# A change to a kernel

A Trainium2 kernel in Tile for eight cores. Each change is traced through the code before it is run; then its result is given, and at the end why.

## The reference

~~~python
import numpy as np
import jax
import jax.numpy as jnp
def _softmax(x, axis=-1):
    return jax.nn.softmax(x, axis=axis)
def _gelu(x):
    return jax.nn.gelu(x, approximate=True)
def _silu(x):
    return jax.nn.silu(x)
def _sigmoid(x):
    return jax.nn.sigmoid(x)
def _layernorm(x, axis=-1, eps=1e-05):
    m = jnp.mean(x, axis=axis, keepdims=True)
    v = jnp.var(x, axis=axis, keepdims=True)
    return (x - m) / jnp.sqrt(v + eps)
def _scatter_add(tgt, idx, src, axis=0):
    return tgt.at[idx].add(src)
def _segment_sum(src, seg, n):
    return jax.ops.segment_sum(src, seg, n)
kernel_name = 'mk_xattn_ffn_d1_seqx_r8_38d9ca'
def setup_float32(seed: int=0):
    np.random.seed(seed)
    _w = jnp.asarray
    def _rec_inputs():
        import jax
        import jax.numpy as jnp
        _rk = jax.random.key(0)
        x = -0.0003929 + 0.9999 * jax.random.normal(jax.random.fold_in(_rk, 1), (8, 256, 256), jnp.float32)
        _lenS = 256 - jax.random.randint(jax.random.fold_in(_rk, 7), (8,), 0, max(1, 256 // 4) + 1, jnp.int32)
        _lenS2 = 1601 - jax.random.randint(jax.random.fold_in(_rk, 8), (8,), 0, max(1, 1601 // 4) + 1, jnp.int32)
        _ctx_2048P = jax.random.normal(jax.random.fold_in(_rk, 11), (8, 16, 256), jnp.float32)
        _ctx_2048c = jax.random.dirichlet(jax.random.fold_in(_rk, 511), 0.3 * jnp.ones((16,), jnp.float32), (8, 1601))
        _ctx_2048t = jnp.einsum('bsk,bkd->bsd', _ctx_2048c, _ctx_2048P)
        _ctx_2048t = _ctx_2048t * jax.lax.rsqrt(jnp.mean(jnp.square(_ctx_2048t)) + 1e-12) * 0.953939
        ctx_2048 = -0.000514642 + 1.00011 * (_ctx_2048t + 0.3 * jax.random.normal(jax.random.fold_in(_rk, 611), (8, 1601, 256), jnp.float32))
        return (x, ctx_2048)
    x, ctx_2048 = _rec_inputs()
    def _L0_xattn_setup():
        import jax, jax.numpy as jnp
        import numpy as np
        FEAT = 256
        G = 16
        DG = FEAT // G
        key = jax.random.key(0)
        ks = jax.random.split(key, 8)
        bs, N1, N2 = (2, 512, 64)
        s = 1.0 / np.sqrt(FEAT)
        return {'ref_feat': jax.random.normal(ks[0], (bs, N1, FEAT), jnp.float32), 'sup_feat': jax.random.normal(ks[1], (bs, N2, FEAT), jnp.float32), 'W_fc': jax.random.normal(ks[2], (FEAT, FEAT), jnp.float32) * s, 'b_fc': jnp.zeros((FEAT,), jnp.float32), 'W_q': jax.random.normal(ks[3], (FEAT, FEAT), jnp.float32) * s, 'b_q': jnp.zeros((FEAT,), jnp.float32), 'W_k': jax.random.normal(ks[4], (FEAT, FEAT), jnp.float32) * s, 'b_k': jnp.zeros((FEAT,), jnp.float32), 'W_v': jax.random.normal(ks[5], (FEAT, FEAT, 1, 1), jnp.float32) * 0.01, 'b_v': jnp.zeros((FEAT,), jnp.float32)}
    _L0_xattn_all = _L0_xattn_setup()
    _L0_xattn_in = {k: v for k, v in _L0_xattn_all.items() if k in ('W_fc', 'b_fc', 'W_q', 'b_q', 'W_k', 'b_k', 'W_v', 'b_v')}
    del _L0_xattn_all
    def _L0_ffn_setup():
        import jax, jax.numpy as jnp
        import numpy as np
        H, I, E, K = (256, 512, 8, 2)
        B, S = (1, 256)
        def _silu_mul(gu):
            d = gu.shape[-1] // 2
            return jax.nn.silu(gu[..., :d]) * gu[..., d:]
        key = jax.random.key(0)
        ks = jax.random.split(key, 6)
        w_scale = 0.02
        return {'x': jax.random.normal(ks[0], (B, S, H), jnp.float32), 'gate_w': jax.random.normal(ks[1], (H, E), jnp.float32) * w_scale, 'base_gate_up': jax.random.normal(ks[2], (H, 2 * I), jnp.float32) * w_scale, 'base_down': jax.random.normal(ks[3], (I, H), jnp.float32) * w_scale, 'expert_gate_up': jax.random.normal(ks[4], (E, H, 2 * I), jnp.float32) * w_scale, 'expert_down': jax.random.normal(ks[5], (E, I, H), jnp.float32) * w_scale}
    _L0_ffn_all = _L0_ffn_setup()
    _L0_ffn_in = {k: v for k, v in _L0_ffn_all.items() if k in ('gate_w', 'base_gate_up', 'base_down', 'expert_gate_up', 'expert_down')}
    del _L0_ffn_all
    return {'x': x, 'ctx_2048': ctx_2048, 'L0_xattn_W_fc': _L0_xattn_in['W_fc'], 'L0_xattn_b_fc': _L0_xattn_in['b_fc'], 'L0_xattn_W_q': _L0_xattn_in['W_q'], 'L0_xattn_b_q': _L0_xattn_in['b_q'], 'L0_xattn_W_k': _L0_xattn_in['W_k'], 'L0_xattn_b_k': _L0_xattn_in['b_k'], 'L0_xattn_W_v': _L0_xattn_in['W_v'], 'L0_xattn_b_v': _L0_xattn_in['b_v'], 'L0_ffn_gate_w': _L0_ffn_in['gate_w'], 'L0_ffn_base_gate_up': _L0_ffn_in['base_gate_up'], 'L0_ffn_base_down': _L0_ffn_in['base_down'], 'L0_ffn_expert_gate_up': _L0_ffn_in['expert_gate_up'], 'L0_ffn_expert_down': _L0_ffn_in['expert_down']}
def reference_float32(x, ctx_2048, L0_xattn_W_fc, L0_xattn_b_fc, L0_xattn_W_q, L0_xattn_b_q, L0_xattn_W_k, L0_xattn_b_k, L0_xattn_W_v, L0_xattn_b_v, L0_ffn_gate_w, L0_ffn_base_gate_up, L0_ffn_base_down, L0_ffn_expert_gate_up, L0_ffn_expert_down):
    import jax
    import jax.numpy as jnp
    def _L0_xattn_ref(ref_feat, sup_feat, W_fc, b_fc, W_q, b_q, W_k, b_k, W_v, b_v):
        import jax, jax.numpy as jnp
        import numpy as np
        FEAT = 256
        G = 16
        DG = FEAT // G
        bs, N1, _ = ref_feat.shape
        sup = jax.nn.relu(sup_feat @ W_fc.T + b_fc)
        ref = jax.nn.relu(ref_feat @ W_fc.T + b_fc)
        q = (ref @ W_q.T + b_q).reshape(bs, N1, G, DG)
        k = (sup @ W_k.T + b_k).reshape(bs, -1, G, DG)
        aff = jnp.einsum('bqhd,bkhd->bhqk', q, k) * (1.0 / np.sqrt(DG))
        p = jax.nn.softmax(aff, axis=-1)
        out_h = jnp.einsum('bhqk,bkf->bhqf', p, sup)
        Wv = W_v.reshape(G, DG, FEAT)
        attn = jnp.einsum('bhqf,hjf->bqhj', out_h, Wv).reshape(bs, N1, FEAT) + b_v
        return ref + attn
    def _L0_ffn_ref(x, gate_w, base_gate_up, base_down, expert_gate_up, expert_down):
        import jax, jax.numpy as jnp
        import numpy as np
        H, I, E, K = (256, 512, 8, 2)
        B, S = (1, 256)
        def _silu_mul(gu):
            d = gu.shape[-1] // 2
            return jax.nn.silu(gu[..., :d]) * gu[..., d:]
        base_y = _silu_mul(x @ base_gate_up) @ base_down
        b, s, h = x.shape
        xf = x.reshape(-1, h)
        n = xf.shape[0]
        n_exp = gate_w.shape[1]
        probs = jax.nn.softmax((xf @ gate_w).astype(jnp.float32), axis=-1)
        w, idx = jax.lax.top_k(probs, K)
        w = (w / w.sum(axis=-1, keepdims=True)).astype(x.dtype)
        comb = jnp.zeros((n, n_exp), x.dtype).at[jnp.arange(n)[:, None], idx].add(w)
        out = jnp.zeros_like(xf)
        for e in range(n_exp):
            y = _silu_mul(xf @ expert_gate_up[e]) @ expert_down[e]
            out = out + comb[:, e:e + 1] * y
        return out.reshape(b, s, h) + base_y
    x = x + _L0_xattn_ref(_layernorm(x, axis=-1), ctx_2048, L0_xattn_W_fc, L0_xattn_b_fc, L0_xattn_W_q, L0_xattn_b_q, L0_xattn_W_k, L0_xattn_b_k, L0_xattn_W_v, L0_xattn_b_v)
    x = x + _L0_ffn_ref(_layernorm(x, axis=-1), L0_ffn_gate_w, L0_ffn_base_gate_up, L0_ffn_base_down, L0_ffn_expert_gate_up, L0_ffn_expert_down)
    return x
_drawn_inputs = setup_float32
def setup_float32(seed=0):
    import zlib
    import numpy as np
    out = dict(_drawn_inputs(seed))
    spreads = {'L0_xattn_b_fc': (0.0, 0.1),
     'L0_xattn_b_q': (0.0, 0.8),
     'L0_xattn_b_k': (0.0, 0.8),
     'L0_xattn_b_v': (0.0, 0.1)}
    factors = {'L0_xattn_W_q': 8.0,
     'L0_xattn_W_k': 8.0,
     'L0_ffn_gate_w': 4.73,
     'L0_ffn_base_gate_up': 2.917,
     'L0_ffn_base_down': 2.918,
     'L0_ffn_expert_gate_up': 4.088,
     'L0_ffn_expert_down': 4.101}
    for name, (base, spread) in spreads.items():
        noise = np.random.default_rng([zlib.crc32(name.encode()), seed]).standard_normal(out[name].shape)
        drawn = base * np.exp(spread * noise) if base else spread * noise
        out[name] = jnp.asarray(drawn.astype(out[name].dtype))
    for name, factor in factors.items():
        out[name] = (out[name] * factor).astype(out[name].dtype)
    return out
def setup_inputs():
    return {k: jnp.asarray(v).astype(jnp.bfloat16) for k, v in setup_float32(0).items()}
def reference(**inputs):
    out = reference_float32(**{k: v.astype(jnp.float32) for k, v in inputs.items()})
    return jax.tree.map(lambda v: v.astype(jnp.bfloat16), out)
~~~

## The kernel

This version passes the check below. Lines that stand in the diff are not repeated here, as marked.

~~~python
import concourse.tile as tile
from concourse import bass, mybir
from concourse.masks import make_identity
F32 = mybir.dt.float32
BF = mybir.dt.bfloat16
FH = mybir.dt.float16
I32 = mybir.dt.int32
ACT = mybir.ActivationFunctionType
OP = mybir.AluOpType
AX = mybir.AxisListType
P = 128
NK = 1601
NT = 13
NP = NT * P
CH = [(0, 3), (3, 7), (7, 11), (11, 13)]
NSUB = 384
H = 16
DG = 16
E = 8
MARGIN = 65.0
CORES = ("core_a", "core_b", "hbm")
def input_shard_spec():
    return {"x": (CORES, None, None), "ctx_2048": (CORES, None, None)}
def ktile(j):
    return (j * P, min(P, NK - j * P))
class Kern:
    def __init__(self, tc, ins, outs):
        self.tc, self.nc, self.ins, self.out = tc, tc.nc, ins, outs[0]
    def bank(self, shape, dt):
        return self.ps["m"].tile(shape, dt, name="m")
    def warm(self, n):
        nc = self.nc
# ... lines 33 to 39 stand in the diff
        nc, ins, sb = self.nc, self.ins, self.const
        x, ctx = ins["x"], ins["ctx_2048"]
        row = lambda n: ins[n][:].rearrange("(o f) -> o f", o=1)
        def rows(n, eng, part=1):
            t = sb.tile([part, 256], BF, name=n)
            eng.dma_start(out=t[:], in_=row(n) if part == 1 else row(n).broadcast_to([part, 256]))
            return t
        def w2(n, eng):
            w = sb.tile([P, 2, 256], BF, name=n)
            src = ins["L0_xattn_" + n]
            src = src[:, :, 0, 0] if n == "W_v" else src[:, :]
            eng.dma_start(out=w[:], in_=src.rearrange("(t p) f -> p t f", p=P))
            return w
        self.c, self.w = [], {}
        for a, (j0, j1) in enumerate(CH):
            self.c.append(sb.tile([P, j1 - j0, 256], BF, name=f"c{a}"))
        self.x = sb.tile([P, 2, 256], BF, name="x_sb")
        def cload(a):
            j0, j1 = CH[a]
            full = min(j1 * P, NK) // P - j0
            nc.sync.dma_start(out=self.c[a][:, 0:full, :], in_=ctx[0, j0 * P : (j0 + full) * P].rearrange("(j p) f -> p j f", p=P))
            if (j0 + full) < j1:
                nc.sync.dma_start(out=self.c[a][: NK - (j0 + full) * P, full, :], in_=ctx[0, (j0 + full) * P : NK])
        cload(0)
        self.w["W_fc"] = w2("W_fc", nc.scalar)
        nc.scalar.dma_start(out=self.x[:], in_=x[0].rearrange("(t p) f -> p t f", p=P))
        self.bfr = rows("L0_xattn_b_fc", nc.gpsimd)
        self.bkr = rows("L0_xattn_b_k", nc.gpsimd)
        self.bqr = rows("L0_xattn_b_q", nc.gpsimd)
        self.w["W_k"] = w2("W_k", nc.sync)
        self.w["W_q"] = w2("W_q", nc.scalar)
        cload(1)
        cload(2)
        cload(3)
        self.w["W_v"] = w2("W_v", nc.sync)
        self.bfb = sb.tile([P, 256], BF, name="bfb")
        nc.sync.dma_start(out=self.bfb[:], in_=row("L0_xattn_b_fc").broadcast_to([P, 256]))
        self.bvb = rows("L0_xattn_b_v", nc.sync, P)
        self.gw = sb.tile([64, 4, E], BF, name="gw")
        nc.sync.dma_start(out=self.gw[:], in_=ins["L0_ffn_gate_w"][:, :].rearrange("(c p) e -> p c e", p=64))
        self.wgu, self.wd = [], []
        for e in range(E + 1):
            gu = ins["L0_ffn_base_gate_up"][:, :] if e == 0 else ins["L0_ffn_expert_gate_up"][e - 1]
            dn = ins["L0_ffn_base_down"][:, :] if e == 0 else ins["L0_ffn_expert_down"][e - 1]
            a = sb.tile([P, 4, 512], BF, name=f"wgu{e}")
            for half in range(2):
                nc.sync.dma_start(out=a[64 * half : 64 * half + 64], in_=gu[:, 512 * half : 512 * half + 512].rearrange("(c p) f -> p c f", p=64))
            b = sb.tile([P, 4, 256], BF, name=f"wd{e}")
            nc.sync.dma_start(out=b[:], in_=dn.rearrange("(c p) f -> p c f", p=P))
            self.wgu.append(a)
            self.wd.append(b)
    def consts(self):
        nc, sb = self.nc, self.const
        self.idb = sb.tile([P, P], BF, name="idb")
        make_identity(nc, self.idb[:])
        self.idh = sb.tile([P, P], FH, name="idh")
        nc.gpsimd.tensor_copy(out=self.idh[:], in_=self.idb[:])
        self.one = sb.tile([1, 1], BF, name="one")
        nc.vector.memset(self.one[:], 1.0)
        self.wqT = sb.tile([P, 2, H, 32], BF, name="wqT")
        self.wkT = sb.tile([P, 2, H, 32], BF, name="wkT")
        nc.vector.memzero(self.wkT[:])
        nc.gpsimd.memzero(self.wqT[:])
        self.pm = sb.tile([P, 2], F32, name="pm")
        nc.vector.memset(self.pm[:], 0.0)
        for j in range(4):
            nc.vector.memset(self.pm[32 * j : 32 * j + 32, j % 2 : j % 2 + 1], 0.25)
        self.bpad = sb.tile([1, 2, H, 32], BF, name="bpad")
        nc.vector.memzero(self.bpad[:])
        nc.vector.memset(self.bpad[:, 0, :, 16:17], 1.0)
        self.Mp = sb.tile([P, 2, 4, 320], FH, name="Mp")
        nc.gpsimd.memzero(self.Mp[:])
        self.V = [sb.tile([P, H, 17], FH, name=f"V{j}") for j in range(NT)]
        nc.gpsimd.memset(self.V[NT - 1][:], 0.0)
        for j in range(NT):
            n = min(P, NK - j * P)
            nc.gpsimd.memset(self.V[j][:n, :, 16:17], 1.0)
        self.kT = [sb.tile([P, NP], FH, name=f"kT{g}") for g in range(4)]
        for g in range(4):
            nc.gpsimd.memset(self.kT[g][:, NK:NP], 0.0)
    def wtrans(self, n, dst, padded, eng):
        nc = self.nc
        ps = self.bank([P, 2, 256], BF)
        for ic in range(2):
            for oc in range(2):
                nc.tensor.transpose(ps[:, ic, oc * P : (oc + 1) * P], self.w[n][:, oc, ic * P : (ic + 1) * P], self.idb[:])
        if padded:
            o, i = dst[:].rearrange("p c h d -> p (c h) d")[:, :, 0:16], ps[:].rearrange("p c (h d) -> p (c h) d", d=16)
        else:
            o, i = dst[:], ps[:]
        if eng == "v":
            nc.vector.tensor_copy(out=o, in_=i)
        else:
            nc.scalar.copy(o, i)
    def biascols(self):
        nc, sb = self.nc, self.const
        for k, r in ((0, self.bkr), (1, self.bqr)):
            nc.gpsimd.tensor_copy(out=self.bpad[:, k, :, 0:16], in_=r[:].rearrange("p (h d) -> p h d", d=16))
        ps = self.bank([P, 10], F32)
        for oc in range(2):
            nc.tensor.matmul(ps[:, 8 + oc : 9 + oc], lhsT=self.bfr[:, oc * P : (oc + 1) * P], rhs=self.one[:], start=True, stop=True)
        for k in range(2):
            for g in range(4):
                nc.tensor.matmul(ps[:, k * 4 + g : k * 4 + g + 1], lhsT=self.bpad[:, k, g * 4 : g * 4 + 4, :].rearrange("p h d -> p (h d)"), rhs=self.one[:], start=True, stop=True)
        self.bc = sb.tile([P, 10], F32, name="bc")
        nc.vector.tensor_copy(out=self.bc[:], in_=ps[:])
    def rsqrt(self, v, nm):
        nc, sb = self.nc, self.small
        y = sb.tile([P, 1], F32, name=nm + "y")
# ... lines 149 to 155 stand in the diff
        return y
    def stats(self, src, nm):
        nc, sb = self.nc, self.small
        mv = sb.tile([P, 2], F32, name=nm + "mv")
        st = sb.tile([P, 6], F32, name=nm + "st")
        nc.vector.bn_stats(out=st[:], in_=src)
# ... lines 162 to 187 stand in the diff
        for c in range(2):
            nc.tensor.matmul(ps[:], lhsT=self.wqT[:, c, g * 4 : g * 4 + 4, :].rearrange("p h d -> p (h d)"), rhs=self.refT[:, c, :], start=c == 0, stop=c == 1)
        qs = self.small.tile([P, 256], FH, name="qs")
# ... lines 191 to 233 stand in the diff
        j0, j1 = CH[a]
        k0, n = j0 * P, min(j1 * P, NK) - j0 * P
        ps = self.bank([P, 512], F32)
        for c in range(2):
            nc.tensor.matmul(ps[:, :n], lhsT=self.wkT[:, c, g * 4 : g * 4 + 4, :].rearrange("p h d -> p (h d)"), rhs=self.supT[a][:, c, :n], start=c == 0, stop=c == 1)
        if act:
# ... lines 240 to 259 stand in the diff
            pr = [self.bank([P, 512], F32) for r in range(2)]
            for r in range(2):
                s = slice(64 * r, 64 * r + 64)
                nc.tensor.matmul(pr[r][:, :nsub], lhsT=self.q0[g][s, t, b, :], rhs=self.kT[g][s, :nsub], start=True, stop=True)
# ... lines 264 to 269 stand in the diff
        qb = self.const.tile([P, 2, P], FH, name=f"qb{t}{g}")
        nc.vector.tensor_add(out=qb[:], in0=ps[:], in1=self.q0[g][:, t, :, :])
        self.qb[t, g] = qb
    def unit(self, t, g, j0):
        nc = self.nc
        if j0 == 0:
            self.pt[t, g] = self.work.tile([P, NT, 4, P], BF, name="pt", bufs=3)
        pt, qb = self.pt[t, g], self.qb[t, g]
        nj = min(2, NT - j0)
        ps = self.ps["aff"].tile([P, 2, 2, 256], F32, name="aff")
        for j in range(j0, j0 + nj):
            for r in range(2):
# ... lines 282 to 296 stand in the diff
        nc.vector.tensor_add(out=at[:], in0=at[:], in1=acc[1][:])
        nc.gpsimd.tensor_copy(out=self.S[:, t, g * 4 : g * 4 + 4], in_=at[:, :, 16])
        nc.vector.reciprocal(out=rec[:], in_=at[:, :, 16])
        nc.vector.tensor_mul(out=at[:, :, 0:16], in0=at[:, :, 0:16], in1=rec[:].unsqueeze(2).to_broadcast([P, 4, 16]))
        nc.vector.tensor_add(out=self.x1[t][:, g * 64 : (g + 1) * 64].rearrange("p (h d) -> p h d", d=16), in0=at[:, :, 0:16], in1=self.xr[t][:, g * 64 : (g + 1) * 64].rearrange("p (h d) -> p h d", d=16))
    def norm2(self, t):
        nc = self.nc
        mv = self.stats(self.x1[t][:], f"l2{t}")
# ... lines 305 to 323 stand in the diff
        nc.vector.tensor_scalar(out=nm[:], in0=m8[:, 0:1], scalar1=-1.0, scalar2=None, op0=OP.mult)
        ex = sb.tile([P, E], F32, name=f"ex{t}")
        nc.scalar.activation(ex[:], lg[:], ACT.Exp, bias=nm[:])
        cm = sb.tile([P, E], F32, name=f"cm{t}")
        sm = sb.tile([P, 1], F32, name=f"sm{t}")
        nc.vector.scalar_tensor_tensor(out=cm[:], in0=lg[:], scalar=m8[:, 1:2], in1=ex[:], op0=OP.is_ge, op1=OP.mult, accum_out=sm[:])
# ... lines 330 to 349 stand in the diff
        ac = self.work.tile([P, 4, P], BF, name="ac", bufs=3)
        nc.scalar.activation(th[:], gp, ACT.Tanh, scale=0.5)
        if t == 0:
            nc.vector.tensor_copy(out=us[:], in_=up)
        else:
            nc.scalar.copy(us[:], up)
        nc.vector.scalar_tensor_tensor(out=a[:], in0=th[:], scalar=1.0, in1=gp, op0=OP.add, op1=OP.mult)
        (nc.gpsimd if t == 0 else nc.vector).tensor_mul(out=ac[:], in0=a[:], in1=us[:])
# ... lines 358 to 461 stand in the diff
~~~

## The check

Each version is built for the chip and then run in the instruction-level simulator with its race detector on. The run must end, and the outputs must be finite and agree with the reference within bounds. A version can fail by a data race, a semaphore race, a deadlock, NaN or inf, wrong values, a read of memory that it has not written, or a refusal by the build. The simulator fills memory that was never written with NaN and refuses most reads of bytes that still belong to an earlier tile. Tile gives a tile its slot at its first write; tiles of one tag take their slots in the order in which the code first writes them, while other ready work may be reordered; a deadlock over slots is found when the kernel is built.

## Change 1, to the kernel above

~~~diff
--- before.py
+++ after.py
@@ -33,7 +33,7 @@
         z = self.const.tile([P, 512], BF, name="zeros")
         nc.vector.memset(z[:], 0.0)
         ps = self.bank([P, 512], F32)
-        nc.scalar.activation(z[:, 0:1], z[:, 1:2], ACT.Exp)
+        nc.scalar.activation(self.const.tile([P, 1], BF, name="first")[:], z[:, 1:2], ACT.Exp)
         for _ in range(n):
             nc.tensor.matmul(ps[:], lhsT=z[:, 0:P], rhs=z[:], start=True, stop=True)
     def load(self):
@@ -149,7 +149,7 @@
         t = sb.tile([P, 1], F32, name=nm + "t")
         nc.vector.tensor_single_scalar(out=t[:].bitcast(I32), in_=v.bitcast(I32), scalar=1, op=OP.logical_shift_right)
         nc.vector.tensor_scalar(out=y[:].bitcast(I32), in0=t[:].bitcast(I32), scalar1=-1.0, scalar2=1597463007.0, op0=OP.mult, op1=OP.add)
-        for _ in range(2):
+        for _ in range(3):
             nc.vector.scalar_tensor_tensor(out=t[:], in0=y[:], scalar=v, in1=y[:], op0=OP.mult, op1=OP.mult)
             nc.vector.tensor_scalar(out=t[:], in0=t[:], scalar1=-0.5, scalar2=1.5, op0=OP.mult, op1=OP.add)
             nc.vector.tensor_mul(out=y[:], in0=y[:], in1=t[:])
@@ -162,26 +162,35 @@
         nc.vector.bn_aggr(out=mv[:], in_=st[:])
         nc.vector.tensor_scalar(out=mv[:, 1:2], in0=mv[:, 1:2], scalar1=1e-5, scalar2=None, op0=OP.add)
         return mv
-    def query(self):
-        nc, sb = self.nc, self.const
-        r = sb.tile([P, 2, 256], FH, name="r")
+    def norm1(self):
+        nc = self.nc
+        self.r = self.const.tile([P, 2, 256], FH, name="r")
         mvs = [self.stats(self.x[:, t, :], f"l1{t}") for t in range(2)]
         for t in range(2):
             y = self.rsqrt(mvs[t][:, 1:2], f"r1{t}")
-            nc.vector.tensor_scalar(out=r[:, t, :], in0=self.x[:, t, :], scalar1=mvs[t][:, 0:1], scalar2=y[:, 0:1], op0=OP.subtract, op1=OP.mult)
+            nc.vector.tensor_scalar(out=self.r[:, t, :], in0=self.x[:, t, :], scalar1=mvs[t][:, 0:1], scalar2=y[:, 0:1], op0=OP.subtract, op1=OP.mult)
+    def rtrans(self):
+        nc = self.nc
         ps = self.bank([P, 2, 256], FH)
         for c in range(2):
             for t in range(2):
-                nc.tensor.transpose(ps[:, c, t * P : (t + 1) * P], r[:, t, c * P : (c + 1) * P], self.idh[:])
-        rT = sb.tile([P, 2, 256], FH, name="rT")
-        nc.vector.tensor_copy(out=rT[:], in_=ps[:])
-        refT = sb.tile([P, 2, 256], FH, name="refT")
+                nc.tensor.transpose(ps[:, c, t * P : (t + 1) * P], self.r[:, t, c * P : (c + 1) * P], self.idh[:])
+        self.rT = self.const.tile([P, 2, 256], FH, name="rT")
+        nc.vector.tensor_copy(out=self.rT[:], in_=ps[:])
+    def refs(self):
+        nc = self.nc
+        self.refT = self.const.tile([P, 2, 256], FH, name="refT")
         for oc in range(2):
             ps = self.bank([P, 256], F32)
             for ic in range(2):
-                nc.tensor.matmul(ps[:], lhsT=self.wfT[:, ic, oc * P : (oc + 1) * P], rhs=rT[:, ic, :], start=ic == 0, stop=ic == 1)
-            nc.scalar.activation(refT[:, oc, :], ps[:], ACT.Relu, bias=self.bc[:, 8 + oc : 9 + oc])
-        self.rT, self.refT = rT, refT
+                nc.tensor.matmul(ps[:], lhsT=self.wfT[:, ic, oc * P : (oc + 1) * P], rhs=self.rT[:, ic, :], start=ic == 0, stop=ic == 1)
+            self.relu("av"[oc], self.refT[:, oc, :], ps[:], oc)
+    def relu(self, eng, out, in_, oc):
+        nc = self.nc
+        if eng == "a":
+            nc.scalar.activation(out, in_, ACT.Relu, bias=self.bc[:, 8 + oc : 9 + oc])
+        else:
+            nc.vector.tensor_scalar(out=out, in0=in_, scalar1=self.bc[:, 8 + oc : 9 + oc], scalar2=0.0, op0=OP.add, op1=OP.max)
     def qgroup(self, g):
         nc = self.nc
         ps = self.bank([P, 256], F32)
@@ -191,43 +200,45 @@
         nc.vector.tensor_scalar(out=qs[:], in0=ps[:], scalar1=self.bc[:, 4 + g : 5 + g], scalar2=None, op0=OP.add)
         q = self.const.tile([P, 2, 2, P], FH, name=f"q0{g}")
         for b in range(2):
-            eng = nc.vector if g == 0 else nc.gpsimd
-            eng.tensor_scalar(out=q[:, :, b, :], in0=qs[:].rearrange("p (t q) -> p t q", t=2), scalar1=self.pm[:, b : b + 1], scalar2=None, op0=OP.mult)
+            nc.vector.tensor_scalar(out=q[:, :, b, :], in0=qs[:].rearrange("p (t q) -> p t q", t=2), scalar1=self.pm[:, b : b + 1], scalar2=None, op0=OP.mult)
         self.q0.append(q)
-    def residual(self):
+    def residual(self, t):
         nc, sb = self.nc, self.const
-        self.xr = []
-        for t in range(2):
-            ps = self.bank([P, 256], F32)
-            for c in range(2):
-                nc.tensor.matmul(ps[:], lhsT=self.rT[:, c, t * P : (t + 1) * P], rhs=self.wfT[:, c, :], start=c == 0, stop=c == 1)
-            xb = sb.tile([P, 256], F32, name=f"xb{t}")
-            nc.gpsimd.tensor_add(out=xb[:], in0=self.x[:, t, :], in1=self.bvb[:])
-            xr = sb.tile([P, 256], F32, name=f"xr{t}")
-            nc.vector.tensor_add(out=xr[:], in0=ps[:], in1=self.bfb[:])
-            nc.vector.scalar_tensor_tensor(out=xr[:], in0=xr[:], scalar=0.0, in1=xb[:], op0=OP.max, op1=OP.add)
-            self.xr.append(xr)
-    def sup(self, a):
-        nc, sb = self.nc, self.const
+        ps = self.bank([P, 256], F32)
+        for c in range(2):
+            nc.tensor.matmul(ps[:], lhsT=self.rT[:, c, t * P : (t + 1) * P], rhs=self.wfT[:, c, :], start=c == 0, stop=c == 1)
+        xb = sb.tile([P, 256], F32, name=f"xb{t}")
+        nc.gpsimd.tensor_add(out=xb[:], in0=self.x[:, t, :], in1=self.bvb[:])
+        xr = sb.tile([P, 256], F32, name=f"xr{t}")
+        nc.vector.tensor_add(out=xr[:], in0=ps[:], in1=self.bfb[:])
+        nc.vector.scalar_tensor_tensor(out=xr[:], in0=xr[:], scalar=0.0, in1=xb[:], op0=OP.max, op1=OP.add)
+        self.xr[t] = xr
+    def ctrans(self, a, eng):
+        nc = self.nc
         j0, j1 = CH[a]
         n = min(j1 * P, NK) - j0 * P
-        cT = sb.tile([P, 2, 512], BF, name=f"cT{a}")
+        cT = self.work.tile([P, 2, 512], BF, name="cT", bufs=2)
         ps = self.bank([P, 2, 512], BF)
         for j in range(j1 - j0):
             w = min(P, n - j * P)
             for c in range(2):
                 nc.tensor.transpose(ps[:, c, j * P : j * P + w], self.c[a][:w, j, c * P : (c + 1) * P], self.idb[:w, :w])
-        if a in (1, 2):
+        if eng == "a":
             nc.scalar.copy(cT[:, :, :n], ps[:, :, :n])
         else:
             nc.vector.tensor_copy(out=cT[:, :, :n], in_=ps[:, :, :n])
-        sT = sb.tile([P, 2, 512], FH, name=f"supT{a}")
+        self.cT[a] = cT
+    def sup(self, a, engs="av"):
+        nc = self.nc
+        j0, j1 = CH[a]
+        n = min(j1 * P, NK) - j0 * P
+        sT = self.const.tile([P, 2, 512], FH, name=f"supT{a}")
         ps = self.ps["aff"].tile([P, 2, 512], F32, name="aff")
         for oc in range(2):
             for ic in range(2):
-                nc.tensor.matmul(ps[:, oc, :n], lhsT=self.wfT[:, ic, oc * P : (oc + 1) * P], rhs=cT[:, ic, :n], start=ic == 0, stop=ic == 1)
-        nc.scalar.activation(sT[:, 0, :n], ps[:, 0, :n], ACT.Relu, bias=self.bc[:, 8:9])
-        nc.vector.tensor_scalar(out=sT[:, 1, :n], in0=ps[:, 1, :n], scalar1=self.bc[:, 9:10], scalar2=0.0, op0=OP.add, op1=OP.max)
+                nc.tensor.matmul(ps[:, oc, :n], lhsT=self.wfT[:, ic, oc * P : (oc + 1) * P], rhs=self.cT[a][:, ic, :n], start=ic == 0, stop=ic == 1)
+        for oc in range(2):
+            self.relu(engs[oc], sT[:, oc, :n], ps[:, oc, :n], oc)
         self.supT.append(sT)
     def kgroup(self, a, g, act=False):
         nc = self.nc
@@ -240,20 +251,19 @@
             nc.scalar.activation(self.kT[g][:, k0 : k0 + n], ps[:, :n], ACT.Identity, bias=self.bc[:, g : g + 1])
         else:
             nc.vector.tensor_scalar(out=self.kT[g][:, k0 : k0 + n], in0=ps[:, :n], scalar1=self.bc[:, g : g + 1], scalar2=None, op0=OP.add)
-    def values(self, a):
-        nc = self.nc
-        j0, j1 = CH[a]
-        for j in range(j0, j1, 2):
-            ps = self.bank([P, 2, 256], F32)
-            js = range(j, min(j + 2, j1))
-            for jj in js:
-                w = min(P, NK - jj * P)
-                for c in range(2):
-                    nc.tensor.matmul(ps[:w, jj - j, :], lhsT=self.supT[a][:, c, (jj - j0) * P : (jj - j0) * P + w], rhs=self.wvT[:, c, :], start=c == 0, stop=c == 1)
-            for jj in js:
-                w = min(P, NK - jj * P)
-                nc.vector.tensor_copy(out=self.V[jj][:w, :, 0:16], in_=ps[:w, jj - j, :].rearrange("p (h d) -> p h d", d=16))
-    def shift(self, t, g, nsub):
+    def values(self, j):
+        nc = self.nc
+        ps = self.bank([P, 2, 256], F32)
+        js = range(j, min(j + 2, NT))
+        for jj in js:
+            w = min(P, NK - jj * P)
+            a = next(a for a in range(4) if CH[a][0] <= jj < CH[a][1])
+            for c in range(2):
+                nc.tensor.matmul(ps[:w, jj - j, :], lhsT=self.supT[a][:, c, (jj - CH[a][0]) * P : (jj - CH[a][0]) * P + w], rhs=self.wvT[:, c, :], start=c == 0, stop=c == 1)
+        for jj in js:
+            w = min(P, NK - jj * P)
+            nc.vector.tensor_copy(out=self.V[jj][:w, :, 0:16], in_=ps[:w, jj - j, :].rearrange("p (h d) -> p h d", d=16))
+    def maxima(self, t, g, nsub):
         nc = self.nc
         nm = self.small.tile([P, 2, 2], F32, name="nm", bufs=4)
         for b in range(2):
@@ -264,6 +274,8 @@
             for r in range(2):
                 nc.vector.tensor_reduce(out=nm[:, b, r : r + 1], in_=pr[r][:, :nsub], axis=AX.X, op=OP.max, negate=True)
         nc.vector.tensor_scalar(out=self.Mp[:, t, g, :].rearrange("p (b x) -> p b x", b=2)[:, :, 16:128:64], in0=nm[:], scalar1=-MARGIN, scalar2=None, op0=OP.add)
+    def shift(self, t, g):
+        nc = self.nc
         ps = self.bank([P, 2, P], FH)
         for b in range(2):
             nc.tensor.transpose(ps[:, b, :], self.Mp[:, t, g, b * P : (b + 1) * P], self.idh[:])
@@ -282,15 +294,18 @@
                 s = slice(64 * r, 64 * r + 64)
                 nc.tensor.matmul(ps[:, r, j - j0, :], lhsT=self.kT[g][s, j * P : (j + 1) * P], rhs=qb[s].rearrange("p b q -> p (b q)"), start=True, stop=True)
         nc.scalar.activation(pt[:, j0 : j0 + nj].rearrange("p k (r b) q -> p r k (b q)", r=2), ps[:, :, :nj, :], ACT.Exp)
-    def weigh(self, t, g):
+    def weigh(self, t, g, part):
         nc = self.nc
         pt = self.pt[t, g]
-        acc = [self.bank([P, 4, 17], F32) for r in range(2)]
-        for j in reversed(range(NT)):
+        if part == 0:
+            self.acc = [self.bank([P, 4, 17], F32) for r in range(2)]
+        for j in range(0, 7) if part == 0 else range(7, NT):
             for h in range(4):
                 for r in range(2):
                     s = slice(64 * r, 64 * r + 64)
-                    nc.tensor.matmul(acc[r][:, h, :], lhsT=pt[s, j, h, :], rhs=self.V[j][s, g * 4 + h, :], start=(j == NT - 1 and h == 0), stop=(j == 0), skip_group_check=True)
+                    nc.tensor.matmul(self.acc[r][:, h, :], lhsT=pt[s, j, h, :], rhs=self.V[j][s, g * 4 + h, :], start=(j == 0 and h == 0), stop=(j == NT - 1), skip_group_check=True)
+    def attn(self, t, g):
+        nc, acc = self.nc, self.acc
         rec = self.small.tile([P, 4], F32, name="rec", bufs=4)
         at = self.small.tile([P, 4, 17], F32, name="at", bufs=2)
         nc.vector.tensor_copy(out=at[:], in_=acc[0][:])
@@ -305,19 +320,24 @@
         y = self.rsqrt(mv[:, 1:2], f"r2{t}")
         h = self.work.tile([P, 4, 2, 64], FH, name="h", bufs=2)
         nc.vector.tensor_scalar(out=h[:], in0=self.x1[t][:].rearrange("p (c k) -> p c k", c=4).unsqueeze(2).to_broadcast([P, 4, 2, 64]), scalar1=mv[:, 0:1], scalar2=y[:, 0:1], op0=OP.subtract, op1=OP.mult)
+        self.h[t] = h
+    def htrans(self, t):
+        nc, h = self.nc, self.h[t]
         ps = self.bank([P, 4, P], FH)
         for c in range(4):
             nc.tensor.transpose(ps[:, c, :], h[:, c].rearrange("p a k -> p (a k)"), self.idh[:])
         hT = self.work.tile([P, 4, P], FH, name="hT", bufs=2)
         nc.vector.tensor_copy(out=hT[:], in_=ps[:])
         self.hT[t] = hT
-    def route(self, t):
-        nc, sb = self.nc, self.small
+    def logits(self, t):
+        nc = self.nc
         ps = self.bank([P, E], F32)
         for c in range(4):
             nc.tensor.matmul(ps[:], lhsT=self.hT[t][0:64, c, :], rhs=self.gw[:, c, :], start=c == 0, stop=c == 3)
-        lg = sb.tile([P, E], F32, name=f"lg{t}")
-        nc.vector.tensor_copy(out=lg[:], in_=ps[:])
+        self.lg[t] = self.small.tile([P, E], F32, name=f"lg{t}")
+        nc.vector.tensor_copy(out=self.lg[t][:], in_=ps[:])
+    def route(self, t):
+        nc, sb, lg = self.nc, self.small, self.lg[t]
         m8 = sb.tile([P, 8], F32, name=f"m8{t}")
         nc.vector.max(out=m8[:], in_=lg[:])
         nm = sb.tile([P, 1], F32, name=f"nm1{t}")
@@ -330,20 +350,23 @@
         nc.vector.reciprocal(out=sm[:], in_=sm[:])
         nc.vector.tensor_scalar(out=cm[:], in0=cm[:], scalar1=sm[:, 0:1], scalar2=0.5, op0=OP.mult, op1=OP.mult)
         self.cm[t] = cm
-    def gateup(self, t, e):
-        nc = self.nc
-        if t == 1 and e % 3 != 0:
-            pp = self.ps["aff"].tile([P, 2, 4, P], F32, name="aff")
-            gp, up = pp[:, 0], pp[:, 1]
-        else:
-            gp, up = self.bank([P, 4, P], F32)[:], self.bank([P, 4, P], F32)[:]
-        pr = (gp, up)
-        hT = self.hT[t]
-        for i in range(4):
+    def gateup(self, t, e, part):
+        nc = self.nc
+        if part == 0:
+            if t == 1 and e % 2 == 1:
+                pp = self.ps["aff"].tile([P, 2, 4, P], F32, name="aff")
+                self.pr[t, e] = (pp[:, 0], pp[:, 1])
+            else:
+                self.pr[t, e] = (self.bank([P, 4, P], F32)[:], self.bank([P, 4, P], F32)[:])
+        pr, hT = self.pr[t, e], self.hT[t]
+        for i in (2 * part, 2 * part + 1):
             for c in range(4):
                 for r in range(2):
                     s = slice(64 * r, 64 * r + 64)
                     nc.tensor.matmul(pr[r][:, i, :], lhsT=self.wgu[e][s, c, i * P : (i + 1) * P], rhs=hT[s, c, :], start=c == 0, stop=c == 3)
+    def silu(self, t, e):
+        nc = self.nc
+        gp, up = self.pr[t, e]
         th = self.work.tile([P, 4, P], FH, name="th", bufs=3)
         us = self.work.tile([P, 4, P], BF, name="us", bufs=3)
         a = self.work.tile([P, 4, P], BF, name="a", bufs=3)
@@ -358,104 +381,126 @@
         self.ac[t, e] = ac
     def down(self, t, e):
         nc = self.nc
-        y = [self.bank([P, 256], F32) for r in range(2)]
+        self.y = y = [self.bank([P, 256], F32) for r in range(2)]
         for i in range(4):
             for r in range(2):
                 s = slice(64 * r, 64 * r + 64)
                 nc.tensor.matmul(y[r][:], lhsT=self.ac[t, e][s, i, :], rhs=self.wd[e][s, i, :], start=i == 0, stop=i == 3)
+    def add(self, t, e):
+        nc, y = self.nc, self.y
         sc = 0.5 if e == 0 else self.cm[t][:, e - 1 : e]
         for r in range(2):
             out = self.o[:, t, :] if e == E and r == 1 else self.x1[t][:]
             nc.vector.scalar_tensor_tensor(out=out, in0=y[r][:], scalar=sc, in1=self.x1[t][:], op0=OP.mult, op1=OP.add)
     def ffn(self, t):
-        yield lambda: self.norm2(t)
-        yield lambda: self.gateup(t, 0)
-        yield lambda: self.route(t)
-        for e in range(1, E + 1):
-            yield lambda e=e: self.gateup(t, e)
-            yield lambda e=e: self.down(t, e - 1)
-        yield lambda: self.down(t, E)
+        L = [lambda: self.gateup(t, 0, 0), lambda: (self.gateup(t, 0, 1), self.logits(t), self.route(t))]
+        for e in range(1, E + 2):
+            if e <= E:
+                L.append(lambda e=e: (self.gateup(t, e, 0), self.silu(t, e - 1)))
+                L.append(lambda e=e: self.gateup(t, e, 1))
+            else:
+                L.append(lambda e=e: self.silu(t, e - 1))
+            L.append(lambda e=e: (self.down(t, e - 1), self.add(t, e - 1)))
+        return L
     def run(self):
         tc, nc = self.tc, self.nc
         from contextlib import ExitStack
+        ET = mybir.EngineType
         with ExitStack() as es:
             self.const = es.enter_context(tc.sbuf_pool(name="const", bufs=1))
             self.work = es.enter_context(tc.sbuf_pool(name="work", bufs=2))
             self.small = es.enter_context(tc.sbuf_pool(name="small", bufs=2))
             self.ps = {n: es.enter_context(tc.psum_pool(name=n, bufs=b)) for n, b in (("aff", 2), ("m", 4))}
-            self.warm(10)
+            sb = self.const
             self.load()
-            self.consts()
-            sb = self.const
-            self.wfT = sb.tile([P, 2, 256], BF, name="wfT")
-            self.wvT = sb.tile([P, 2, 256], BF, name="wvT")
-            self.S = sb.tile([P, 2, H], F32, name="S")
-            self.x1 = [sb.tile([P, 256], F32, name=f"x1{t}") for t in range(2)]
-            self.o = sb.tile([P, 2, 256], BF, name="o")
-            self.supT, self.q0 = [], []
-            self.qb, self.pt, self.hT, self.cm, self.ac = {}, {}, {}, {}, {}
-            self.wtrans("W_fc", self.wfT, False, "v")
-            self.wtrans("W_k", self.wkT, True, "v")
-            self.biascols()
-            self.sup(0)
-            self.kgroup(0, 0, True)
-            self.wtrans("W_q", self.wqT, True, "s")
-            self.query()
-            self.qgroup(0)
-            self.shift(0, 0, NSUB)
-            self.sup(1)
-            self.kgroup(1, 0, True)
-            for j in (0, 2, 4):
-                self.unit(0, 0, j)
-            for a in (2, 3):
-                self.sup(a)
-                self.kgroup(a, 0)
-            for j in (6, 8, 10, 12):
-                self.unit(0, 0, j)
-            self.kgroup(0, 1)
-            self.qgroup(1)
-            self.shift(0, 1, NSUB)
-            for a in (1, 2, 3):
-                self.kgroup(a, 1)
-            self.wtrans("W_v", self.wvT, False, "v")
-            self.residual()
-            steps = [(t, g) for t in range(2) for g in range(4)]
-            side = {i: [] for i in range(9)}
-            side[1] += [lambda a=a: self.values(a) for a in range(4)]
-            side[1] += [lambda a=a: self.kgroup(a, 2) for a in range(1)] + [lambda: self.qgroup(2), lambda: self.shift(0, 2, NSUB)] + [lambda a=a: self.kgroup(a, 2) for a in range(1, 4)]
-            side[2] += [lambda a=a: self.kgroup(a, 3) for a in range(1)] + [lambda: self.qgroup(3), lambda: self.shift(0, 3, NSUB)] + [lambda a=a: self.kgroup(a, 3) for a in range(1, 4)]
-            side[2] += [lambda: self.shift(1, 0, NSUB), lambda: self.shift(1, 1, NSUB)]
-            side[3] += [lambda: self.shift(1, 2, NSUB), lambda: self.shift(1, 3, NSUB)]
-            f0 = list(self.ffn(0))
-            for i in range(1, 9):
-                if i == 4:
-                    side[4] = f0[:3]
-                if i > 4:
-                    side[i] = f0[3 + (i - 5) * 6 : 3 + (i - 4) * 6]
-                if i == 8:
-                    side[8] = f0[21:]
-                todo = list(side[i])
-                slots = list(range(0, NT, 2)) if i < 8 else [None]
-                for k, j in enumerate(slots):
-                    if j is not None:
-                        self.unit(*steps[i], j)
-                    if k == min(1, len(slots) - 1) and i > 1:
-                        self.weigh(*steps[i - 1])
-                    if i == 4 and k <= 1:
-                        continue
-                    n = -(-len(todo) // (len(slots) - k))
-                    for f in todo[:n]:
-                        f()
-                    todo = todo[n:]
-                    if i == 1 and k == 3:
-                        self.weigh(*steps[0])
-            for f in self.ffn(1):
+            with tc.manual_schedule(engines={ET.PE, ET.Activation, ET.DVE}):
+                self.compute()
+            every = self.work.tile([P, NT, 4, P], BF, name="pt", bufs=3)[:].rearrange("p a b c -> p (a b c)")[:, 0:4096].rearrange("p (r f) -> p r f", r=8)
+            with tc.collective(replica_groups=[list(range(8))], shared_outs=[every], sems=1) as cc:
+                (recv,) = cc.sems
+                cc.remote_dma_broadcast_einops(every, self.o[:].rearrange("p t f -> p (t f)"), remote_sem=recv, repeat="R p f -> S p R f")
+                cc.wait_inc(recv, 16, acquire=[every])
+            nc.sync.dma_start(out=self.out[:, :, :].rearrange("r (t p) f -> p r t f", p=P), in_=every.rearrange("p r (t f) -> p r t f", t=2))
+    def compute(self):
+        nc, sb = self.nc, self.const
+        self.wfT = sb.tile([P, 2, 256], BF, name="wfT")
+        self.wvT = sb.tile([P, 2, 256], BF, name="wvT")
+        self.S = sb.tile([P, 2, H], F32, name="S")
+        self.x1 = [sb.tile([P, 256], F32, name=f"x1{t}") for t in range(2)]
+        self.o = sb.tile([P, 2, 256], BF, name="o")
+        self.supT, self.q0 = [], []
+        for n in ("qb", "pt", "hT", "h", "cm", "ac", "xr", "cT", "pr", "lg"):
+            setattr(self, n, {})
+        self.warm(10)
+        self.consts()
+        self.norm1()
+        self.wtrans("W_fc", self.wfT, False, "a")
+        self.ctrans(0, "a")
+        self.wtrans("W_k", self.wkT, True, "a")
+        self.biascols()
+        self.rtrans()
+        self.sup(0)
+        self.refs()
+        self.ctrans(1, "a")
+        self.kgroup(0, 0, True)
+        self.wtrans("W_q", self.wqT, True, "v")
+        self.qgroup(0)
+        self.sup(1)
+        self.maxima(0, 0, NSUB)
+        self.kgroup(1, 0, True)
+        self.ctrans(2, "a")
+        self.sup(2, "aa")
+        self.shift(0, 0)
+        self.unit(0, 0, 0)
+        self.kgroup(2, 0)
+        self.ctrans(3, "v")
+        self.unit(0, 0, 2)
+        self.sup(3, "vv")
+        self.unit(0, 0, 4)
+        self.kgroup(3, 0)
+        units = [(t, g, j) for t in range(2) for g in range(4) for j in range(0, NT, 2)]
+        K = lambda a, g: lambda: self.kgroup(a, g, a == 1)
+        Q = lambda g: lambda: self.qgroup(g)
+        MX = lambda t, g: lambda: self.maxima(t, g, NSUB)
+        SH = lambda t, g: lambda: self.shift(t, g)
+        V = lambda j: lambda: self.values(j)
+        RS = lambda t: lambda: self.residual(t)
+        W = lambda t, g, p: lambda: self.weigh(t, g, p)
+        AT = lambda t, g: lambda: self.attn(t, g)
+        WV = lambda: self.wtrans("W_v", self.wvT, False, "v")
+        f0, f1 = self.ffn(0), self.ffn(1)
+        side = {
+            3: [K(0, 1), Q(1)],
+            4: [MX(0, 1), K(1, 1)],
+            5: [K(2, 1), SH(0, 1)],
+            6: [K(3, 1), WV],
+            7: [V(0), V(2)], 8: [K(0, 2), Q(2)], 9: [MX(0, 2)], 10: [K(1, 2), V(4)], 11: [SH(0, 2), K(2, 2)], 12: [V(6)], 13: [K(3, 2), V(8)],
+            14: [K(0, 3), Q(3)], 15: [V(10)], 16: [MX(0, 3), V(12)], 17: [K(1, 3), W(0, 0, 0)], 18: [SH(0, 3), K(2, 3), W(0, 0, 1)], 19: [AT(0, 0), K(3, 3), W(0, 1, 0)], 20: [W(0, 1, 1), RS(0)],
+            21: [AT(0, 1), MX(1, 0)], 22: [W(0, 2, 0)], 23: [W(0, 2, 1), SH(1, 0)], 24: [AT(0, 2), MX(1, 1)], 25: [RS(1)], 26: [SH(1, 1)], 27: [MX(1, 2)],
+            28: [SH(1, 2)], 29: [W(0, 3, 0)], 30: [W(0, 3, 1)], 31: [AT(0, 3), lambda: self.norm2(0), MX(1, 3)], 32: [], 33: [lambda: self.htrans(0), SH(1, 3)],
+            37: [W(1, 0, 0), W(1, 0, 1), AT(1, 0)],
+            44: [W(1, 1, 0), W(1, 1, 1), AT(1, 1)],
+            51: [W(1, 2, 0), W(1, 2, 1), AT(1, 2)],
+        }
+        side[18].insert(0, RS(0)); side[20].pop()
+        side[37].insert(0, RS(1)); side[25].pop()
+        k = 0
+        for u in range(3, len(units)):
+            self.unit(*units[u])
+            for f in side.get(u, []):
                 f()
-            every = sb.tile([P, 8, 512], BF, name="every")
-            with tc.collective(replica_groups=[list(range(8))], shared_outs=[every[:]], sems=1) as cc:
-                (recv,) = cc.sems
-                cc.remote_dma_broadcast_einops(every[:], self.o[:].rearrange("p t f -> p (t f)"), remote_sem=recv, repeat="R p f -> S p R f")
-                cc.wait_inc(recv, 16, acquire=[every[:]])
-            nc.sync.dma_start(out=self.out[:, :, :].rearrange("r (t p) f -> p r t f", p=P), in_=every[:].rearrange("p r (t f) -> p r t f", t=2))
+            if u >= 34:
+                n = 1 if u in (37, 44, 51) or u % 2 else 2
+                for f in f0[k : k + n]:
+                    f()
+                k = min(k + n, len(f0) - 6)
+        W(1, 3, 0)(), W(1, 3, 1)()
+        AT(1, 3)()
+        self.norm2(1)
+        for f in f0[k:]:
+            f()
+        self.htrans(1)
+        for f in f1:
+            f()
 def kernel(tc, ins, outs):
     Kern(tc, ins, outs).run()
~~~

### Trace

1. The diff, hunk by hunk.
- `warm`: the Exp output goes to a new tile `first`.
- `rsqrt`: three Newton trips instead of two.
- `query` is split into `norm1`, `rtrans`, `refs` and `relu`; `r` becomes an attribute, as `rT` and `refT` were.
- `qgroup` moves its masked multiply to DVE. `residual(t)` fills `self.xr[t]`.
- `ctrans` uses `cT` from `work` with bufs=2. `sup` takes an engine string.
- `values(j)` handles two tiles. `shift` is split into `maxima` and `shift`.
- `weigh` is split into parts, holding two `m` banks in `self.acc`; `attn` reads them.
- `norm2`/`htrans`, `logits`/`route`, `gateup`/`silu` and `down`/`add` are split, joined through dictionaries.
- `ffn` returns a list. `compute` runs under `manual_schedule` for PE, Activation and DVE, with a table `side` and an index `k` into `f0`. `every` becomes a tile of tag `pt`.

2. `warm` and the first section. Does anything read bytes not yet written? `z` is memset before the Exp reads `z[:, 1:2]`; `first` has no reader. `norm1` writes `self.r` before `rtrans`, `rtrans` writes `self.rT` before `refs`, and `biascols` writes `self.bc` before `sup(0)` and `refs`. `refT` precedes `qgroup(0)`. `ctrans(2)` takes the third `cT` after `sup(1)` has read the first two, so two slots suffice.

3. Operand legality. `relu` on DVE has one PSUM input with `self.bc`, an F32 per-partition column. `qgroup` runs from SBUF to SBUF. In `attn`, `at` is SBUF and only `acc[1]` is PSUM, within the Trainium skill's PSUM page limit of one PSUM tensor input for VectorE. No operand fault appears here.

4. Keys and values. Units have index u = 28t + 7g + j/2, 56 in all. The explicit calls cover u=0,1,2. u=2 reads key tiles 4 and 5, from `kgroup(1, 0)`. u=3 reads 6 and 7, after `kgroup(2, 0)`. u=6 reads tile 12, after `kgroup(3, 0)`. Group 1 begins at u=7: its key pieces run at 3, 4, 5, 6 and `SH(0, 1)` at 5. Group 2 begins at 14, with the last piece at 13 and its shift at 11. Group 3 begins at 21, with the last piece at 19 and its shift at 18. The t=1 shifts run at 23, 26, 28 and 33, before 28, 35, 42 and 49. Values: `V(0)` at 7 through `V(12)` at 16, all before `W(0, 0, 0)` at 17. Each reader follows its writer.

5. `xr`. `side[18].insert(0, RS(0)); side[20].pop()` puts `RS(0)` at 18, ahead of `AT(0, 0)` at 19; the pop removes the last entry of 20, which is the old `RS(0)`. Likewise `RS(1)` is first at 37, ahead of `AT(1, 0)`.

6. `pt` slots, three. (0,3) is first written at u=21, after (0,0) is last read at 18. (1,0) at 28 follows 20; (1,1) at 35 follows 23; (1,2) at 42 follows 30; (1,3) at 49 follows 37. `every` is the ninth tile; earlier ones have been read by 44. Its 4096 columns fit 13·4·128 = 6656. How the collective announces a reused slot is not in the printed code.

7. `weigh` accumulation. `start=(j == 0 and h == 0)` is met once per bank in part 0, and part 1 runs j=7..12 with no start. Each `r` has its own bank, so the row tiles stay in separate banks. Across j and h every write sets or adds as the PSUM page describes: columns of h=1..3 find cleared bits at j=0 and overwrite, then add.

8. `m` banks, four. Does holding `acc` starve PE? From 17 to 19 two are held, and `RS(0)`, `SH(0, 3)` and `K(2, 3)` each need one and release it through DVE before the next but one. Slots come from a free pool, so two remain usable. For the feed-forward at t=0, the previous pair plus the new pair makes four, then `silu` frees two, then `down` takes two. At 37, `pr[0, 1]` holds two and `acc` two. No cycle appears.

9. The index into `f0`. `L` has 2 entries, then 3 for each of e=1..8, then 2 for e=9: 28. Hence `len(f0) - 6` is 22. The entries for e are at 3e−1, 3e, 3e+1, so f0[20] is `gateup(0, 7, 0)` with `silu(0, 6)`, f0[22] is `down(0, 6)` with `add(0, 6)`, and f0[23] is `gateup(0, 8, 0)` with `silu(0, 7)`.

10. The loop by hand: `n = 1 if u in (37, 44, 51) or u % 2 else 2`. After u=34..48, k is 2, 3, 5, 6, 8, 9, 11, 12, 14, 15, 16, 17, 19, 20, 22. The cap has not acted yet, and each entry has run once, in order.

11. Does the cap stop execution or only the index? The code is `for f in f0[k : k + n]: f()` followed by `k = min(k + n, len(f0) - 6)`. The slice is not capped.
- u=49: k=22, n=1; f0[22] runs; k = min(23, 22) = 22.
- u=50: n=2; f0[22] and f0[23] run; k = min(24, 22) = 22.
- u=51: f0[22] again. u=52: f0[22], f0[23]. u=53: f0[22]. u=54: both. u=55: f0[22].
- After the loop, `for f in f0[k:]` begins at 22 once more.
So f0[22] runs seven times in the loop and once after it, eight in all.

12. Is a repeat harmless? `down(0, 6)` recomputes the same product from `self.ac[0, 6]` in fresh banks. `add` is not idempotent: `in0=y[r][:], scalar=sc, in1=self.x1[t][:], op0=OP.mult, op1=OP.add` with `out=self.x1[t][:]`, since e=6 is not `E`. Expert index 5 is added eight times to `x1[0]` instead of once. `cm` is nonzero for tokens with that expert in their top two; with eight experts and 128 tokens per core in tile 0, many such rows exist. `setup_float32` scales the expert weights by about 4.1, making the expert output comparable with the residual. Seven extra copies are far outside rounding.

13. Does the repetition fail sooner, as a slot cycle? `silu(0, 7)` repeats, so `pr[0, 7]` keeps two `m` banks until the final f0[23]. Every run of `gateup(0, 8, 0)` inside the loop takes the other two, which have no later reader because the dictionary entry is replaced. `down(0, 6)` and `acc` at 51 and after the loop use those two in turn. At the end `silu(0, 7)` frees two before `down(0, 7)`. `ac` has three slots: `ac[0, 6]` is held, and the replaced `ac[0, 7]` tiles have no reader. No cycle is found, and the bytes read are all written.

14. Weighing. The prologue, slots, banks and operand rules close on the printed lines. The remaining uncertainty is a builder objection or slot effect around `every` or the banks held in `acc`, which is possible but unshown. The repeated `add(0, 6)` is certain on every schedule, because it is decided while Python traces the code. The forecast is a run that ends with finite outputs whose first-half rows carry one expert eight times, and so wrong values.

Verdict before the run: it gives wrong values (chance of passing: 3 in 100).

### Result

The version gave wrong values.

~~~text
AssertionError: relative error 1.078227e+00 > 2e-2
assert 1.0782272610859331 < 0.02
~~~

## Trying a fix

Step 11 found it, and step 12 gives the effect: `f0[22]`, hence `add(0, 6)`, is traced eight times, behind the relative error of 1.078227 against 2e-2. The slice needs the bound 22 that its index already has, which keeps the six-entry tail. No other printed slice repeats the slip.

~~~diff
--- before.py
+++ after.py
@@ -492,5 +492,5 @@
             if u >= 34:
                 n = 1 if u in (37, 44, 51) or u % 2 else 2
-                for f in f0[k : k + n]:
+                for f in f0[k : min(k + n, len(f0) - 6)]:
                     f()
                 k = min(k + n, len(f0) - 6)
~~~

After u=48 the index is 22, so the slice is empty from u=49 on, and `f0[22]` to `f0[27]` run once each after the loop. `pr[0, 7]` keeps two of the four `m` banks through `W(1, 2, 0)` and `W(1, 3, 0)`, which take the other two and free them in `attn`. The remaining risk is a value fault hidden by the large error, or a slot effect around `every`; both look small. Chance of passing: 90 in 100.

The patched version passed the check.

The patched version passed, which confirms the cause in simulation; it was not run on a chip. The patch cures the fault: it adds no wait and keeps the table, the splits and the six-entry tail. It gives up only the repeated entries beside u=49 to 55. Another place, not tried, is the cap: with `k = k + n` the slices stay disjoint, but the tail is used up inside the loop.

## Why change 1 failed

The rule, from the code: an accumulating step must be traced exactly once, and clamping an index after use does not undo the call. The earlier passing kernel used disjoint slices of its list, ending in `f0[21:]`, so each step ran once. A chip would be harmed too: the repeated additions are in the program itself.

The trace in hindsight. The forecast was right. Steps 9 to 12 decided it, and their counts hold.

Step 6 is false in "earlier ones have been read by 44": `pt` (1,2) is read at 51 and (1,3) after the loop. What was read at 44 is (1,1), three tiles before `every`. Step 3 is false in "`qgroup` runs from SBUF to SBUF": that holds for the masked multiply, while the first DVE step there reads PSUM through `in0=ps[:]`. Step 2 is inexact in saying that `sup(1)` has read the first two `cT` tiles: `sup(0)` reads the first and `sup(1)` the second. Step 1 is false in saying that all the split pairs are "joined through dictionaries": `down` hands its banks to `add` through the plain attribute `self.y`, which is harmless because each `add` is called right after its `down`. None of these slips changes the forecast.

The failing run ended with a numeric comparison, so the doubt left open in step 14, over a builder objection or a slot effect around `every` and `acc`, is settled for the simulator, and the findings of steps 8 and 13 that no slot cycle exists are borne out. Step 6 left the collective's handling of the reused slot unproved; the patched version keeps those lines and passed. No second fault showed.

To carry over. When a work list is spread over a loop with a capped index, run the last trips by hand and check that the slice itself is capped, because any in-place accumulation in a repeated entry is applied again.
